# A change to a kernel

A Trainium2 kernel in raw Bass. Each change is traced through the code before it is run; then its result is given, and at the end why.

## The inputs

From the reference program:

~~~python
kernel_name = 'mk_conv_seq_d2_conv_nhwc512_r4_3c9ce2'
~~~

The reference program's inputs, by name, type and shape:

~~~text
x: float32 [4, 32, 32, 128]
L0_conv_attn_mask: float32 [16, 64, 64]
L0_conv_norm1_g: float32 [128]
L0_conv_norm1_b: float32 [128]
L0_conv_qkv_w: float32 [384, 128]
L0_conv_qkv_b: float32 [384]
L0_conv_proj_w: float32 [128, 128]
L0_conv_proj_b: float32 [128]
L0_conv_norm2_g: float32 [128]
L0_conv_norm2_b: float32 [128]
L0_conv_fc1_w: float32 [1024, 128]
L0_conv_fc1_b: float32 [1024]
L0_conv_fc2_w: float32 [128, 512]
L0_conv_fc2_b: float32 [128]
L1_conv_Wq: float32 [128, 16]
L1_conv_bq: float32 [16]
L1_conv_Wk: float32 [128, 16]
L1_conv_bk: float32 [16]
L1_conv_Wv: float32 [128, 128]
L1_conv_bv: float32 [128]
L1_conv_gamma: float32 [1]
~~~

## The kernel

This version passes the check below. Parts that the changes do not touch are left out, as marked.

~~~python
from contextlib import ExitStack
import concourse.bass as bass
import numpy as np
from concourse import mybir
F32 = mybir.dt.float32
F16 = mybir.dt.float16
BF16 = mybir.dt.bfloat16
ALU = mybir.AluOpType
ACT = mybir.ActivationFunctionType
AX = mybir.AxisListType
B, H, W, DIM = 4, 32, 32, 128
WIN, SHIFT = 8, 4
HEADS, HD = 16, 8
NWIN = (H // WIN) * (W // WIN)
WTOK = WIN * WIN
PAIRS = NWIN * B // 2
# ... lines 17 to 20 left out
HIDDEN = 4 * DIM
HBLK = HIDDEN // 128
CQK = DIM // 8
NB = H * W
BT = NB // 128
# ... lines 26 to 28 left out
ROWS = 32
HP = HEADS // 2
MAXROW = 3 * HD
def at(start, size):
    return bass.ds(start, size)
def build(nc, t):
    ctx = ExitStack()
    with ctx:
        def sb(name, shape, dt=F32):
            return ctx.enter_context(nc.sbuf_tensor(name, shape, dt))
        def sem(name):
            return ctx.enter_context(nc.semaphore(name))
        qkv_w = sb("qkv_w", [128, 3 * DIM])
        qkv_b = sb("qkv_b", [33, 3 * DIM])
        g1b1 = sb("g1b1", [128, 4])
        w_scaled = sb("w_scaled", [128, 2 * HIDDEN])
        qkv_w16 = sb("qkv_w16", [128, 2, 3 * DIM], F16)
        qkv_b16 = sb("qkv_b16", [33, 3 * DIM], F16)
        sel33 = sb("sel33", [33, 128], F16)
        rope = sb("rope", [128, 2, 2, HD])
        ident = sb("ident", [128, 128])
        ident16 = sb("ident16", [128, 128], F16)
        identb = sb("identb", [128, 128], BF16)
        proj_w = sb("proj_w", [64, 2, DIM])
        proj_b = sb("proj_b", [128, DIM])
        fc1_w = sb("fc1_w", [128, 2 * HIDDEN])
        fc1_w16 = sb("fc1_w16", [128, 2, 2 * HIDDEN], F16)
        fc1_b = sb("fc1_b", [128, 2 * HBLK])
        fc1_bias = sb("fc1_bias", [128, 2 * HBLK])
        fc2_w = sb("fc2_w", [128, HBLK, DIM])
        fc2_ws = sb("fc2_ws", [128, HBLK, DIM])
# ... lines 60 to 62 left out
        wv = sb("wv", [128, DIM])
        ln_const = sb("ln_const", [128, 3, TPC])
        ones = sb("ones", [128, 128])
        mask_f = sb("mask_f", [128, 2, NWIN, WTOK])
        mask16 = sb("mask16", [128, 3, 2, NWIN, WTOK], BF16)
        mask_max = sb("mask_max", [128, 2, NWIN])
        mask_any = sb("mask_any", [128, 2, NWIN])
        x_all = sb("x_all", [128, PAIRS, DIM])
        a_all = sb("a_all", [128, PAIRS, 2, HP, HD])
        until_mlp = ExitStack()
        xn_all = until_mlp.enter_context(nc.sbuf_tensor("xn_all", [128, CHUNKS, 2, TPC, 128], F16))
        v_hi = until_mlp.enter_context(nc.sbuf_tensor("v_hi", [128, PAIRS, HP, 2, 2, HD + 1], F16))
        v_lo = until_mlp.enter_context(nc.sbuf_tensor("v_lo", [128, PAIRS, HP, 2, 2, HD + 1], F16))
        ps = ctx.enter_context(nc.psum_tensor("ps", [128, 8, 512], F32))
        loaded = sem("loaded")
        x_loaded = [sem(f"x_loaded{c}") for c in range(CHUNKS)]
        prep_dve = sem("prep_dve")
        prep_pe = sem("prep_pe")
        prep_pool = sem("prep_pool")
        ln_stats = sem("ln_stats")
        ln_pool = sem("ln_pool")
        ln_rstd = sem("ln_rstd")
        ln_norm = sem("ln_norm")
        ln_hi = sem("ln_hi")
        ln_lo = sem("ln_lo")
        ln_turned = sem("ln_turned")
        ln_ready = sem("ln_ready")
        qkv_done = sem("qkv_done")
        rope_done = sem("rope_done")
        vhi_done = sem("vhi_done")
        vlo_done = sem("vlo_done")
        r_done = sem("r_done")
        hi_done = sem("hi_done")
# ... lines 96 to 101 stand in the diff
        mlo_done = sem("mlo_done")
        t2_done = sem("t2_done")
        q2_ready = sem("q2_ready")
        st_done = sem("st_done")
        exp_done = sem("exp_done")
        phi_done = sem("phi_done")
        plo_done = sem("plo_done")
        pv_done = sem("pv_done")
        rec_done = sem("rec_done")
        norm_done = sem("norm_done")
        def wait(eng, s, value):
            if not isinstance(value, int) or value > 0:
                eng.wait_ge(s, value)
        N_LOADS = 20
        with ExitStack() as st:
            def tmp(name, shape, dt=F32):
                return st.enter_context(nc.sbuf_tensor(name, shape, dt))
            stats = tmp("stats", [128, 2, TPC, 6])
            mv = tmp("mv", [128, 2, TPC, 2])
            veps = tmp("veps", [128, 2, TPC])
# ... lines 122 to 125 left out
            xh = tmp("xh", [128, 2, CHUNK], F16)
            xl = tmp("xl", [128, 2, CHUNK], F16)
            mrest = tmp("mrest", [128, 2, NWIN, WTOK])
            with nc.Block() as block:
                @block.sync
                def _(sp):
                    for c in range(CHUNKS):
                        sp.dma_start(x_all[:, TPC * c:TPC * c + TPC, :],
                                     t["x"][:, TPC * c:TPC * c + TPC, :]).then_inc(x_loaded[c], 16)
                        if c == 0:
                            for dst, name in ((qkv_w, "qkv_w"), (qkv_b, "qkv_b"), (g1b1, "g1b1"), (ident16, "ident16"),
                                              (ident, "ident"), (sel33, "sel33")):
                                sp.dma_start(dst[:], t[name]).then_inc(loaded, 16)
                    for dst, name in ((rope, "rope"), (mask_f, "mask"), (identb, "identb"), (proj_w, "proj_w"),
# ... lines 140 to 142 left out
                        sp.dma_start(dst[:], t[name]).then_inc(loaded, 16)
                @block.vector
                def _(dve):
                    def norm(c):
# ... lines 147 to 150 left out
                        for k in range(TPC):
                            last = dve.tensor_scalar(xn[:, c % 2, 128 * k:128 * k + 128], x_all[:, TPC * c + k, :],
                                                     rstd[:, c % 2, k:k + 1], nmr[:, c % 2, k:k + 1], ALU.mult, ALU.add)
                        last.then_inc(ln_norm, 1)
                    def ready(c):
                        dve.wait_ge(ln_turned, c + 1)
                        dve.tensor_copy(xn_all[:, c].rearrange("p s t q -> p (s t q)"),
                                        ps[:, c % 2, :].bitcast(F16)).then_inc(ln_ready, 1)
# ... lines 159 to 175 left out
                    dve.tensor_scalar(w_scaled[:, 0:3 * DIM], qkv_w[:], g1b1[:, 0:1], WSCALE, ALU.mult, ALU.mult)\
                        .then_inc(prep_dve, 1)
                    dve.wait_ge(prep_dve, 1)
                    dve.tensor_copy(qkv_w16[:, 0, :], w_scaled[:, 0:3 * DIM]).then_inc(prep_dve, 1)
# ... lines 180 to 202 left out
                    dve.tensor_tensor(fc1_bias[:], ps[:, 3, 0:2 * HBLK], fc1_b[:], ALU.add).then_inc(prep_dve, 1)
# ... lines 204 to 206 left out
                    dve.tensor_scalar(fc2_ws[:], fc2_w[:], 1.0 / WSCALE, None, ALU.mult).then_inc(prep_dve, 1)
                    m = mask_f[:]
                    dve.tensor_copy(mask16[:, 0], m).then_inc(prep_dve, 1)
                    dve.wait_ge(prep_dve, 13)
                    dve.tensor_tensor(mrest[:], m, mask16[:, 0], ALU.subtract).then_inc(prep_dve, 1)
                    dve.wait_ge(prep_dve, 14)
                    dve.tensor_copy(mask16[:, 1], mrest[:]).then_inc(prep_dve, 1)
                    dve.wait_ge(prep_dve, 15)
                    dve.tensor_tensor(mask16[:, 2], mrest[:], mask16[:, 1], ALU.subtract).then_inc(prep_dve, 1)
                    for part in range(2):
                        dve.tensor_reduce(mask_max[:, part, :], mask16[:, part, 0], AX.X, ALU.max,
                                          apply_absolute_value=True).then_inc(prep_dve, 1)
                @block.gpsimd
                def _(pool):
                    pool.wait_ge(loaded, 16 * N_LOADS)
                    for c in range(CHUNKS):
# ... lines 223 to 225 left out
                        pool.tensor_tensor(veps[:, c % 2, :], mv[:, c % 2, :, 1], ln_const[:, 1, :], ALU.add)\
                            .then_inc(ln_pool, 1)
                        pool.tensor_tensor(nmean[:, c % 2, :], mv[:, c % 2, :, 0], ln_const[:, 2, :], ALU.mult)\
# ... lines 229 to 233 left out
                        pool.tensor_tensor(nmr[:, c % 2, :], nmean[:, c % 2, :], rstd[:, c % 2, :], ALU.mult)\
# ... lines 235 to 238 left out
                        pool.tensor_tensor(xl[:, c % 2, :], xn[:, c % 2, :], xh[:, c % 2, :], ALU.subtract)\
                            .then_inc(ln_lo, 1)
                    pool.wait_ge(prep_dve, 18)
                    pool.partition_all_reduce(mask_any[:].rearrange("p a w -> p (a w)"),
                                              mask_max[:].rearrange("p a w -> p (a w)"), 128,
                                              bass.bass_isa.ReduceOp.max).then_inc(prep_pool, 1)
                    pool.memset(v_hi[:], 0.0).then_inc(prep_pool, 1)
                    pool.memset(v_lo[:], 0.0).then_inc(prep_pool, 1)
                    pool.wait_ge(prep_pool, 3)
                    for e in range(2):
                        pool.memset(v_hi[64 * e:64 * e + 64, :, :, e, :, HD:HD + 1], WSCALE).then_inc(prep_pool, 1)
                @block.scalar
                def _(act):
                    for c in range(CHUNKS):
# ... lines 253 to 256 left out
                        act.activation(xh[:, c % 2, :], xn[:, c % 2, :], ACT.Copy).then_inc(ln_hi, 1)
                @block.tensor
                def _(pe):
                    pe.wait_ge(loaded, 16 * N_LOADS)
                    for c in range(CHUNKS):
                        pe.wait_ge(ln_lo, c + 1)
                        if c >= 2:
                            pe.wait_ge(ln_ready, c - 1)
                        out = ps[:, c % 2, :].bitcast(F16).rearrange("p (s t q) -> p s t q", s=2, t=TPC)
                        for s, src in enumerate((xh, xl)):
                            for k in range(TPC):
                                last = pe.transpose(out[:, s, k, :], src[:, c % 2, 128 * k:128 * k + 128], ident16[:])
                        last.then_inc(ln_turned, 1)
                    pe.matmul(ps[0:33, 2, 0:3 * DIM], g1b1[:, 1:2].broadcast_to([128, 33]), qkv_w[:], start=True,
                              stop=True).then_inc(prep_pe, 1)
                    for k in range(2 * HBLK):
                        last = pe.matmul(ps[:, 3, k:k + 1], fc1_w[:, 128 * k:128 * k + 128], g1b1[:, 3:4],
                                         start=True, stop=True)
                    last.then_inc(prep_pe, 1)
        with ExitStack() as st:
            def tmp(name, shape, dt=F32):
                return st.enter_context(nc.sbuf_tensor(name, shape, dt))
            ta = tmp("ta", [128, 2, 2, HEADS, HD])
            tb = tmp("tb", [128, 2, 2, HEADS, HD])
            rot = tmp("rot", [128, 2, 2, HEADS, HD])
# ... lines 282 to 295 stand in the diff
                for n in range(FIRST, LOOP_FROM):
                    body(n, n // 2, n % 2)
                with eng.Fori(LOOP_FROM // 2, LOOP_TO // 2) as it:
                    for u in range(2):
                        body(it * 2 + u, it, u)
                for n in range(LOOP_TO, LAST + 1):
# ... lines 302 to 423 stand in the diff
                            lo = q_rows[:, u, :, MAXROW + 1]
                            dve.tensor_scalar(hi, mx[:, u, :], -1.0 / MSCALE, None, ALU.mult).then_inc(mhi_done, 1)
# ... lines 426 to 524 stand in the diff
        until_mlp.close()
        x2_all = sb("x2_all", [128, B, NWIN, WTOK])
        a_ready = sem("a_ready")
        a_turned = sem("a_turned")
        at_act = sem("at_act")
        at_dve = sem("at_dve")
        xb_ready = sem("xb_ready")
        prj_done = sem("prj_done")
        x1_ready = sem("x1_ready")
        l2_stats = sem("l2_stats")
        l2_pool = sem("l2_pool")
        l2_rstd = sem("l2_rstd")
        l2_norm = sem("l2_norm")
        l2_hi = sem("l2_hi")
        l2_lo = sem("l2_lo")
        l2_turned = sem("l2_turned")
        l2_ready = sem("l2_ready")
        gate_done = sem("gate_done")
        up_done = sem("up_done")
# ... lines 544 to 548 left out
        with ExitStack() as st:
            def tmp(name, shape, dt=F32):
                return st.enter_context(nc.sbuf_tensor(name, shape, dt))
            a_s = tmp("a_s", [128, 2, TPC, 2, 64])
            a_t = tmp("a_t", [64, 2, 2, 2 * TPC, 64])
            xb = tmp("xb", [128, 2, TPC, DIM])
            x1 = tmp("x1", [128, 2, TPC, DIM])
# ... lines 556 to 562 left out
            yh = tmp("yh", [128, 2, CHUNK], F16)
            yl = tmp("yl", [128, 2, CHUNK], F16)
            y_t = tmp("y_t", [128, 2, 2, CHUNK], F16)
# ... lines 566 to 568 left out
            def steps(eng, body):
                body(0, 0, True, False)
                body(1, 1, True, True)
                with eng.Fori(1, CHUNKS // 2) as it:
                    for u in range(2):
                        body(it * 2 + u, u, True, True)
                body(CHUNKS, 0, False, True)
            with nc.Block() as block:
                @block.gpsimd
                def _(pool):
                    pool.wait_ge(norm_done, PAIRS)
                    def body(c, u, front, back):
                        if not front:
                            return
                        wait(pool, a_turned, c - 1)
                        pool.tensor_copy(a_s[:, u].rearrange("p t e d -> p (t e d)"),
                                         a_all[:, at(c * TPC, TPC)].rearrange("p t e h d -> p (t e h d)"))\
                            .then_inc(a_ready, 1)
                        wait(pool, x1_ready, c - 1)
                        pool.tensor_tensor(xb[:, u], x_all[:, at(c * TPC, TPC)],
                                           proj_b[:].unsqueeze(1).broadcast_to([128, TPC, DIM]), ALU.add).then_inc(xb_ready, 1)
                        pool.wait_ge(l2_stats, c * 2 + 2)
                        wait(pool, l2_norm, c - 1)
                        pool.tensor_tensor(veps[:, u, :], mv[:, u, :, 1], ln_const[:, 1, :], ALU.add).then_inc(l2_pool, 1)
                        pool.tensor_tensor(nmean[:, u, :], mv[:, u, :, 0], ln_const[:, 2, :], ALU.mult).then_inc(l2_pool, 1)
# ... lines 594 to 596 left out
                        pool.tensor_tensor(nmr[:, u, :], nmean[:, u, :], rstd[:, u, :], ALU.mult).then_inc(l2_rstd, 1)
                        pool.wait_ge(l2_hi, c + 1)
                        wait(pool, l2_turned, c - 1)
                        pool.tensor_tensor(yl[:, u, :], yn[:, u, :], yh[:, u, :], ALU.subtract).then_inc(l2_lo, 1)
                    steps(pool, body)
                @block.tensor
                def _(pe):
                    pe.wait_ge(norm_done, PAIRS)
# ... lines 605 to 609 left out
                    def fc2(c, k):
                        pe.wait_ge(h_done, c * HBLK + k + 1)
                        pe.matmul(ps[:, 7, :], fc2_ws[:, k, :], hid[:, k % 2, :], start=(k == 0), stop=False,
                                  skip_group_check=True).then_inc(h_used, 1)
                    def body(c, u, front, back):
                        if front:
                            pe.wait_ge(a_ready, c + 1)
                            wait(pe, at_act, c)
                            wait(pe, at_dve, c)
                            for k in range(2 * TPC):
                                last = pe.matmul(ps[0:64, k // 4, 128 * (k % 4):128 * (k % 4) + 128],
                                                 a_s[:, u, k // 2, k % 2, :], ident[:], start=(k % 4 == 0), stop=True,
                                                 skip_group_check=True)
                            last.then_inc(a_turned, 1)
                        if back:
                            b = c - 1
                            v = 1 - u
                            for k in range(HBLK):
                                if k == 0:
                                    pe.wait_ge(l2_ready, b + 1)
                                wait(pe, silu_done, b * HBLK + (k - 1) if not isinstance(b, int) or b * HBLK + k > 1 else 0)
                                fc1(b, v, HBLK + k, 3 + 2 * (k % 2), gate_done)
                                wait(pe, h_done, b * HBLK + (k - 1) if not isinstance(b, int) or b * HBLK + k > 1 else 0)
                                fc1(b, v, k, 4 + 2 * (k % 2), up_done)
                                if k == 1:
                                    wait(pe, x2_done, b)
                                if k >= 1:
                                    fc2(b, k - 1)
                        if front:
                            pe.wait_ge(at_act, c + 1)
                            pe.wait_ge(at_dve, c + 1)
                            wait(pe, l2_ready, c)
                            for k in range(TPC):
                                for r in range(2):
                                    last = pe.matmul(ps[:, 2, 128 * k:128 * k + 128],
                                                     a_t[:, u, r, 2 * k:2 * k + 2, :],
                                                     proj_w[:, r, :], start=(k == 0 and r == 0), stop=(r == 1),
                                                     skip_group_check=True)
# ... lines 648 to 665 left out
                def _(dve):
                    def body(c, u, front, back):
                        if front:
                            dve.wait_ge(a_turned, c + 1)
                            wait(dve, prj_done, c - 1)
                            dve.tensor_copy(a_t[:, u, :, 0:TPC, :], ps[0:64, 0, :].rearrange("p (k r q) -> p r k q", r=2, q=64))\
                                .then_inc(at_dve, 1)
                        if back:
                            b = c - 1
                            for k in range(HBLK):
# ... lines 676 to 679 left out
                                dve.scalar_tensor_tensor(out=hid[:, k % 2, :], in0=ps[:, 4 + 2 * (k % 2), :],
                                                         scalar=fc1_bias[:, k:k + 1], in1=sg[:, k % 2, :], op0=ALU.add,
                                                         op1=ALU.mult).then_inc(h_done, 1)
                        if front:
                            dve.wait_ge(prj_done, c + 1)
                            dve.wait_ge(xb_ready, c + 1)
                            wait(dve, mlp_done, c - 1)
                            dve.tensor_tensor(x1[:, u].rearrange("p t q -> p (t q)"), ps[:, 2, :],
                                              xb[:, u].rearrange("p t q -> p (t q)"), ALU.add).then_inc(x1_ready, 1)
                            dve.wait_ge(x1_ready, c + 1)
                            wait(dve, l2_rstd, c - 1)
# ... lines 691 to 699 left out
                            wait(dve, l2_lo, c - 1)
# ... lines 701 to 709 left out
                def _(act):
                    def body(c, u, front, back):
                        if front:
                            act.wait_ge(a_turned, c + 1)
                            wait(act, prj_done, c - 1)
                            act.activation(a_t[:, u, :, TPC:2 * TPC, :],
                                           ps[0:64, 1, :].rearrange("p (k r q) -> p r k q", r=2, q=64), ACT.Copy).then_inc(at_act, 1)
# ... lines 717 to 725 left out
                        if front:
                            act.wait_ge(l2_norm, c + 1)
                            wait(act, l2_turned, c - 1)
                            act.activation(yh[:, u, :], yn[:, u, :], ACT.Copy).then_inc(l2_hi, 1)
# ... lines 730 to 759 left out
        with ExitStack() as st:
            def tmp(name, shape, dt=F32):
                return st.enter_context(nc.sbuf_tensor(name, shape, dt))
            xs = tmp("xs", [128, NB])
# ... lines 764 to 768 left out
            mx = tmp("mx4", [128, BT])
# ... lines 770 to 779 left out
            with nc.Block() as block:
                @block.gpsimd
                def _(pool):
# ... lines 783 to 790 left out
                    def body(b, it, u):
                        pool.wait_ge(o_ready, b + 1)
                        pool.tensor_copy(xs[:], x2_all[:, at(b, 1)].rearrange("p a w q -> p (a w q)")).then_inc(xs_ready, 1)
# ... lines 794 to 801 left out
                def _(pe):
                    pe.wait_ge(pads_set, 4)
                    def body(b, it, u):
# ... lines 805 to 810 left out
                        for n in range(BT):
                            last = pe.matmul(ps[:, 4 + n // 4, 128 * (n % 4):128 * (n % 4) + 128],
                                             xs[:, 128 * n:128 * n + 128], wv[:], start=(n % 4 == 0), stop=True,
                                             skip_group_check=True)
# ... lines 815 to 854 left out
                def _(dve):
                    def body(b, it, u):
                        for k, rows in ((0, f_rows), (1, g_rows)):
# ... lines 858 to 860 left out
                            dve.scalar_tensor_tensor(out=rows[0:64, :], in0=fgh[:, k, :], scalar=fg_b[:, 2 + k:3 + k],
                                                     in1=fg[:, k, :], op0=ALU.mult, op1=ALU.add).then_inc(fg_ready, 1)
# ... lines 863 to 870 left out
                        dve.tensor_scalar(mtmp[96:97, :], m96, -1.0 / MSCALE, None, ALU.mult).then_inc(mrow_tmp, 1)
                        dve.tensor_scalar(f_rows[64:65, :], m64, -1.0 / MSCALE, None, ALU.mult).then_inc(mrow_ready, 1)
                        dve.wait_ge(mrow_tmp, b + 1)
                        dve.scalar_tensor_tensor(out=f_rows[96:97, :], in0=m96, scalar=-1.0 / MSCALE,
                                                 in1=mtmp[96:97, :], op0=ALU.mult, op1=ALU.subtract)\
# ... lines 876 to 879 left out
                        dve.reciprocal(rden[:], ps[:, 0:2, :].rearrange("p a b -> p (a b)")).then_inc(rden_done, 1)
                        dve.wait_ge(rden_done, b + 1)
                        dve.wait_ge(pv4_done, b * BT + BT)
                        dve.tensor_tensor(o4[:], ps[:, 2:4, :].rearrange("p a b -> p (a b)"), rden[:], ALU.mult)\
                            .then_inc(scaled_done, 1)
                        dve.wait_ge(scaled_done, b * 2 + 1)
                        dve.tensor_scalar(rden[:], o4[:], cols[:, 2:3], cols[:, 1:2], ALU.add, ALU.mult)\
                            .then_inc(scaled_done, 1)
                        dve.wait_ge(scaled_done, b * 2 + 2)
                        dve.wait_ge(stored[u], it * 16 + 16)
                        dve.tensor_tensor(ob[:, u, :], rden[:], xs[:], ALU.add).then_inc(o_ready, 1)
                    batches(dve, body)
                @block.scalar
                def _(act):
                    def body(b, it, u):
# ... lines 895 to 899 left out
                        act.activation(val[:].rearrange("p n d -> p (n d)"), ps[:, 4:6, :].rearrange("p a b -> p (a b)"),
                                       ACT.Copy).then_inc(v_ready, 1)
                        for m in range(BT):
# ... lines 903 to 906 left out
                            act.activation(e4[:, m % 3, :], ps[:, 4 + 2 * (m % 2):6 + 2 * (m % 2), :]
                                           .rearrange("p a b -> p (a b)"), ACT.Exp).then_inc(exp4_done, 1)
                    batches(act, body)
                @block.sync
                def _(sp):
                    for u in range(2):
                        sp.sem_inc(stored[u], 16)
                    def body(b, it, u):
                        sp.wait_ge(o_ready, b + 2)
                        sp.dma_start(t["out"][at(b, 1)].rearrange("a p n -> (a p) n"), ob[:, u, :]).then_inc(stored[u], 16)
# ... lines 917 to 919 left out
def _rope_tables():
    d1 = HD // 4
    inv = (10000.0 ** (-(np.arange(d1, dtype=np.float32) / d1))).astype(np.float32)
    pos = np.arange(WIN, dtype=np.float32)
    ang = pos[:, None] * inv
    rows = np.broadcast_to(ang[:, None, :], (WIN, WIN, d1)).reshape(WTOK, d1)
    cols = np.broadcast_to(ang[None, :, :], (WIN, WIN, d1)).reshape(WTOK, d1)
    a = np.concatenate([rows, cols], 1).astype(np.float32)
    cos, sin = np.cos(a), np.sin(a)
    c = np.concatenate([cos, cos], 1)
    s = np.concatenate([sin, -sin], 1)
    table = np.stack([c, s]) / WSCALE
    both = np.stack([table * HD ** -0.5, table], 2)
    both = np.concatenate([both, both], 1)
    return np.ascontiguousarray(both.transpose(1, 0, 2, 3)).astype(np.float32)
def kernel(**inputs):
    import concourse.bacc as bacc
    from concourse.bass_utils import run_bass_kernel_spmd
    def a(name):
        return np.asarray(inputs[name])
    def L0(name):
        return a("L0_conv_" + name)
    def L1(name):
        return a("L1_conv_" + name)
# ... lines 944 to 952 stand in the diff
    fc1_b = L0("fc1_b").reshape(2 * HBLK, 128).T
    zero = np.zeros(DIM, np.float32)
    lo_f = np.repeat(np.array([0, 0, -1, -1], np.float32), CQK)
    lo_g = np.repeat(np.array([0, -1, 0, -1], np.float32), CQK)
    sel = np.zeros((33, 128), np.float16)
    sel[0], sel[32] = 1, 1
    data = {
        "x": x.transpose(1, 0, 2),
        "qkv_w": qkv_w.T,
        "qkv_b": np.broadcast_to(qkv_b, (33, 3 * DIM)),
        "g1b1": np.stack([L0("norm1_g"), L0("norm1_b"), L0("norm2_g"), L0("norm2_b")], 1),
        "ident16": np.eye(128, dtype=np.float16),
        "ident": np.eye(128, dtype=np.float32),
        "sel33": sel,
        "rope": _rope_tables(),
        "mask": np.concatenate([both, both], 0),
        "identb": np.eye(128, dtype=np.float32).astype(mybir.dt.np(mybir.dt.bfloat16)),
        "proj_w": proj,
        "proj_b": np.broadcast_to(L0("proj_b"), (128, DIM)),
        "fc1_w": L0("fc1_w").T,
        "fc1_b": fc1_b,
        "fc2_w": L0("fc2_w").T.reshape(HBLK, 128, DIM).transpose(1, 0, 2),
        "cols": np.stack([L0("fc2_b"), np.broadcast_to(L1("gamma"), (DIM,)), L1("bv"), zero], 1),
        "fg_w": np.stack([np.tile(L1("Wq"), (1, 4)), np.tile(L1("Wk"), (1, 4))], 1),
        "fg_b": np.stack([np.tile(L1("bq"), 4), np.tile(L1("bk"), 4), lo_f, lo_g], 1),
        "wv": L1("Wv"),
        "ln_const": np.broadcast_to(np.array([-0.5, EPS, -1], np.float32)[:, None], (128, 3, TPC)),
        "ones": np.ones((128, 128), np.float32),
# ... lines 981 to 983 left out
    for name, v in data.items():
        v = np.ascontiguousarray(v)
        arrays["in_" + name] = v
        t[name] = nc.dram_tensor("in_" + name, v.shape, mybir.dt.from_np(v.dtype), kind="ExternalInput").ap()
    t["out"] = nc.dram_tensor("out", (B, DIM, NB), F32, kind="ExternalOutput").ap()
    build(nc, t)
    got = run_bass_kernel_spmd(nc, [arrays], core_ids=[0]).results[0]["out"]
    y = np.asarray(got).reshape(B, DIM, nh, nw, WIN, WIN).transpose(0, 2, 4, 3, 5, 1).reshape(B, H, W, DIM)
    return np.roll(y, (SHIFT, SHIFT), (1, 2))
~~~

## The check

Each version is built for the chip and then run in the instruction-level simulator with its race detector on. The run must end, and the outputs must be finite and agree with the reference within bounds. A version can fail by a data race, a semaphore race, a deadlock, NaN or inf, wrong values, a read of memory that it has not written, or a refusal by the build. The simulator fills memory that was never written with NaN and refuses most reads of bytes that still belong to an earlier tile. The race detector takes semaphore waits and drains, with what follows from them, as order. Queue order serves between TensorE's matmuls and transposes, except in the row-tile case below; on another engine it does not order a compute instruction's write after an earlier compute instruction's read, whatever the distance. It also counts as data races, when nothing orders them, two engines on one PSUM bank and 32-partition quadrant, reads included; two matmuls from different row tiles of one tiling mode into one bank and quadrant; and two Pool instructions in which different Q7 cores both read or both write the same 16 partitions, the cores being counted from each operand's start partition. A wait on an engine's compute instruction covers its earlier compute instructions. Most reads of SBUF or PSUM bytes last written under another tensor's name are refused, padding included.

## Change 1, to the kernel above

~~~diff
--- before.py
+++ after.py
@@ -96,6 +96,7 @@
         lo_done = sem("lo_done")
         t1_done = sem("t1_done")
         qk_ready = sem("qk_ready")
+        ka_ready = sem("ka_ready")
         s_done = sem("s_done")
         max_done = sem("max_done")
         mhi_done = sem("mhi_done")
@@ -282,14 +283,19 @@
             q_rows = tmp("q_rows", [128, 2, HEADS, ROWS], F16)
             k_rows = tmp("k_rows", [128, 2, HEADS, ROWS], F16)
             q_t = tmp("q_t", [128, 2, 4, 128], F16)
-            k_t = tmp("k_t", [128, 2, 4, 128], F16)
+            k_t = tmp("k_t", [128, 2, 4, 4, 128], F16)
             q_t2 = tmp("q_t2", [128, 2, 4, 128], F16)
             mx = tmp("mx", [128, 2, HEADS])
-            e_buf = tmp("e_buf", [128, 2, 4, 256])
-            p_hi = tmp("p_hi", [128, 2, 4, 256], F16)
-            p_lo = tmp("p_lo", [128, 2, 4, 256], F16)
-            rec = tmp("rec", [128, 2, 2, 4, 2])
+            e_buf = tmp("e_buf", [128, 2, HEADS, WTOK])
+            p_hi = tmp("p_hi", [128, 2, HEADS, WTOK], F16)
+            p_lo = tmp("p_lo", [128, 2, HEADS, WTOK], F16)
+            rec = tmp("rec", [128, 2, HP, 2])
             rows_set = st.enter_context(nc.semaphore("rows_set"))
+            S_BANK, ST_BANK, QKV_BANK, T1_BANK, T2_BANK, PV_BANK = 0, 2, 4, 5, 6, 7
+            qkv_ps = ps[:, QKV_BANK, :]
+            t1_ps = ps[:, T1_BANK, :].bitcast(F16).rearrange("p (a c q) -> p a c q", a=2, c=4)
+            t2_ps = ps[:, T2_BANK, 0:256].bitcast(F16).rearrange("p (c q) -> p c q", c=4)
+            pv_ps = ps[:, PV_BANK, 0:HP * 4 * (HD + 1)].rearrange("p (h e r d) -> p h e r d", h=HP, e=2, r=2)
             FIRST, LAST = -2, PAIRS + 1
             LOOP_FROM, LOOP_TO = 4, PAIRS - 2
             def steps(eng, body):
@@ -302,122 +308,109 @@
                     body(n, n // 2, n % 2)
             def valid(n, lag):
                 return not isinstance(n, int) or 0 <= n - lag < PAIRS
-            def qk_bank(u):
-                return ps[:, 0, 256:512]
+            def turned_keys(copy, u, groups):
+                for j in groups:
+                    rows = slice(ROWS * j, ROWS * j + ROWS)
+                    last = copy(k_t[rows, u, j], t1_ps[rows, 1])
+                return last
             with nc.Block() as block:
                 @block.tensor
                 def _(pe):
                     pe.wait_ge(ln_ready, CHUNKS)
                     pe.wait_ge(prep_dve, 18)
                     pe.wait_ge(prep_pool, 5)
-                    pe.wait_ge(rows_set, 3)
-                    def project(i, it, u):
-                        c, k = it // 2 if isinstance(it, int) else None, None
-                        first = True
-                        for xs, ws in ((0, 0), (0, 1), (1, 0)):
-                            x = tokens(i, xs)
-                            pe.matmul(ps[:, 0, 256:512], x, qkv_w16[:, ws, 0:256], start=first, stop=False,
-                                      skip_group_check=True)
-                            pe.matmul(ps[:, 1, 256:384], x, qkv_w16[:, ws, 256:384], start=first, stop=False,
-                                      skip_group_check=True)
-                            first = False
-                        pe.matmul(ps[:, 0, 256:512], sel33[:], qkv_b16[:, 0:256], start=False, stop=True,
-                                  skip_group_check=True)
-                        pe.matmul(ps[:, 1, 256:384], sel33[:], qkv_b16[:, 256:384], start=False, stop=True,
-                                  skip_group_check=True).then_inc(qkv_done, 1)
+                    pe.wait_ge(rows_set, 4)
                     def tokens(i, s):
                         if isinstance(i, int):
                             return xn_all[:, i // TPC, s, i % TPC, :]
                         return xn_flat[:, at((i // TPC) * (2 * CHUNK) + (i % TPC) * 128 + s * CHUNK, 128)]
                     xn_flat = xn_all[:].rearrange("p c s t q -> p (c s t q)")
-                    def add_mask(out_bank, w, side, part):
-                        for j in range(4):
-                            mm = mask16[:, part, side, at(w, 1), :].broadcast_to([128, 4, WTOK])
-                            pe.matmul(ps[:, out_bank + j, 0:256].rearrange("p (c k) -> p c k", c=4),
-                                      identb[:], mm, start=False, stop=False, skip_group_check=True)
-                    def scores(out_bank, left, right, w, side, depth):
-                        def heads(c):
-                            for j in range(4):
+                    def project(i):
+                        for n, (xs, ws) in enumerate(((0, 0), (0, 1), (1, 0))):
+                            pe.matmul(qkv_ps[:, 0:3 * DIM], tokens(i, xs), qkv_w16[:, ws, :], start=(n == 0), stop=False)
+                        pe.matmul(qkv_ps[:, 0:3 * DIM], sel33[:], qkv_b16[:], start=False, stop=True)\
+                            .then_inc(qkv_done, 1)
+                    def add_mask(bank, w, side, part):
+                        for b in range(2):
+                            mm = mask16[:, part, side, at(w, 1), :].broadcast_to([128, 8, WTOK])
+                            pe.matmul(ps[:, bank + b, :].rearrange("p (h k) -> p h k", h=8), identb[:], mm,
+                                      start=False, stop=False, skip_group_check=True)
+                    def any_part(part, w):
+                        return pe.value_load(mask_any[0:1, part, at(w, 1)].bitcast(mybir.dt.int32))
+                    def scores(bank, left, right, w, side):
+                        def heads(hs):
+                            for h in hs:
                                 for e in range(2):
                                     last = pe.matmul(
-                                        ps[64 * e:64 * e + 64, out_bank + j, 64 * c:64 * c + 64],
-                                        left[ROWS * j:ROWS * j + depth, c, 64 * e:64 * e + 64],
-                                        right[ROWS * j:ROWS * j + depth, c, 64 * e:64 * e + 64],
-                                        start=(c == 0), stop=(c == 3), skip_group_check=True)
+                                        ps[64 * e:64 * e + 64, bank + h // 8, WTOK * (h % 8):WTOK * (h % 8) + WTOK],
+                                        left(h, e), right(h, e), start=(h % 8 == 0), stop=(h >= HEADS - 2),
+                                        skip_group_check=True)
                             return last
-                        for c in range(3):
-                            heads(c)
+                        heads(range(HEADS - 2))
                         with pe.If(any_part(0, w) > 0):
-                            add_mask(out_bank, w, side, 0)
+                            add_mask(bank, w, side, 0)
                             with pe.If(any_part(1, w) > 0):
-                                add_mask(out_bank, w, side, 1)
-                                add_mask(out_bank, w, side, 2)
-                        return heads(3)
-                    def any_part(part, w):
-                        return pe.value_load(mask_any[0:1, part, at(w, 1)].bitcast(mybir.dt.int32))
+                                add_mask(bank, w, side, 1)
+                                add_mask(bank, w, side, 2)
+                        return heads(range(HEADS - 2, HEADS))
+                    def turn(out, rows):
+                        for c in range(4):
+                            last = pe.transpose(out[:, c, :], rows[:, 4 * c:4 * c + 4, :].rearrange("p h r -> p (h r)"),
+                                                ident16[:])
+                        return last
                     def body(n, it, u):
+                        v = 1 - u
+                        def queries(buf, par):
+                            return lambda h, e: buf[:, par, h // 4, 64 * e:64 * e + 64]
+                        def keys(par):
+                            return lambda h, e: k_t[:, par, h % 4, h // 4, 64 * e:64 * e + 64]
                         if valid(n, 0):
                             wait(pe, qk_ready, n + 1)
+                            wait(pe, ka_ready, n + 1)
                             wait(pe, max_done, n)
-                            if valid(n, -1):
-                                wait(pe, rope_done, n + 2)
-                                wait(pe, vlo_done, n + 2)
-                            scores(0, q_t[:, u], k_t[:, u], it, 0, MAXROW).then_inc(s_done, 1)
+                            scores(S_BANK, queries(q_t, u), keys(u), it, 0).then_inc(s_done, 1)
+                        if valid(n, -2):
+                            wait(pe, rope_done, n + 2)
+                            wait(pe, vlo_done, n + 2)
+                            project(n + 2)
                         if valid(n, 1):
                             wait(pe, q2_ready, n)
                             wait(pe, exp_done, n - 1)
-                            wait(pe, norm_done, n - 2)
-                            scores(4, k_t[:, 1 - u], q_t2[:, 1 - u], it if u else it - 1, 1, ROWS).then_inc(st_done, 1)
-                        if valid(n, -2):
-                            if valid(n, 0):
-                                wait(pe, max_done, n + 1)
-                            else:
-                                wait(pe, rope_done, n + 2)
-                                wait(pe, vlo_done, n + 2)
-                            project(n + 2, it + 1, u)
+                            scores(ST_BANK, keys(v), queries(q_t2, v), it if u else it - 1, 1).then_inc(st_done, 1)
                         if valid(n, -1):
                             wait(pe, lo_done, n + 2)
-                            if valid(n, 0):
-                                wait(pe, max_done, n + 1)
-                            for c in range(4):
-                                pe.transpose(ps[:, 2, 256:512].bitcast(F16)[:, 128 * c:128 * c + 128],
-                                             q_rows[:, 1 - u, 4 * c:4 * c + 4, :].rearrange("p h r -> p (h r)"), ident16[:])
-                                last = pe.transpose(ps[:, 3, 256:512].bitcast(F16)[:, 128 * c:128 * c + 128],
-                                                    k_rows[:, 1 - u, 4 * c:4 * c + 4, :].rearrange("p h r -> p (h r)"), ident16[:])
-                            last.then_inc(t1_done, 1)
+                            wait(pe, qk_ready, n + 1)
+                            wait(pe, ka_ready, n + 1)
+                            turn(t1_ps[:, 0], q_rows[:, v])
+                            turn(t1_ps[:, 1], k_rows[:, v]).then_inc(t1_done, 1)
                         if valid(n, 0):
                             wait(pe, mlo_done, n + 1)
-                            wait(pe, exp_done, n)
-                            for c in range(4):
-                                last = pe.transpose(ps[:, 4, 256:512].bitcast(F16)[:, 128 * c:128 * c + 128],
-                                                    q_rows[:, u, 4 * c:4 * c + 4, :].rearrange("p h r -> p (h r)"), ident16[:])
-                            last.then_inc(t2_done, 1)
+                            wait(pe, q2_ready, n)
+                            turn(t2_ps, q_rows[:, u]).then_inc(t2_done, 1)
                         if valid(n, 2):
                             i = n - 2
                             wait(pe, plo_done, n - 1)
-                            if valid(n, 1):
-                                wait(pe, exp_done, n)
-                            else:
-                                wait(pe, norm_done, n - 2)
+                            wait(pe, norm_done, n - 2)
                             for hp in range(HP):
-                                j, m = hp // 2, hp % 2
-                                out = ps[:, 5 + hp // 4, 256 + 36 * (hp % 4):256 + 36 * (hp % 4) + 36]
-                                for k, (p, v) in enumerate(((p_hi, v_hi), (p_hi, v_lo), (p_lo, v_hi))):
-                                    last = pe.matmul(out, p[:, u, j, 128 * m:128 * m + 128],
-                                                     v[:, at(i, 1), hp].rearrange("p a e r d -> p (a e r d)"),
-                                                     start=(k == 0 and hp % 4 == 0), stop=(k == 2), skip_group_check=True)
+                                out = pv_ps[:, hp].rearrange("p e r d -> p (e r d)")
+                                for k, (p, w) in enumerate(((p_hi, v_hi), (p_hi, v_lo), (p_lo, v_hi))):
+                                    last = pe.matmul(out, p[:, u, 2 * hp:2 * hp + 2, :].rearrange("p h q -> p (h q)"),
+                                                     w[:, at(i, 1), hp].rearrange("p a e r d -> p (a e r d)"),
+                                                     start=(k == 0 and hp == 0), stop=(k == 2), skip_group_check=True)
                             last.then_inc(pv_done, 1)
                     steps(pe, body)
                 @block.vector
                 def _(dve):
+                    dve.memset(k_t[:].bitcast(F32), 0.0).then_inc(rows_set, 1)
                     dve.memset(q_rows[:], 0.0).then_inc(rows_set, 1)
                     dve.memset(k_rows[:], 0.0).then_inc(rows_set, 1)
-                    dve.wait_ge(rows_set, 2)
+                    dve.wait_ge(rows_set, 3)
                     dve.memset(k_rows[:, :, :, MAXROW:MAXROW + 2], MSCALE).then_inc(rows_set, 1)
                     def body(n, it, u):
+                        v = 1 - u
                         if valid(n, 0):
                             dve.wait_ge(s_done, n + 1)
-                            dve.tensor_reduce(mx[:, u, :], ps[:, 0:4, 0:256].rearrange("p j (c k) -> p c j k", c=4),
+                            dve.tensor_reduce(mx[:, u, :], ps[:, S_BANK:S_BANK + 2, :].rearrange("p b (h k) -> p (b h) k", h=8),
                                               AX.X, ALU.max).then_inc(max_done, 1)
                             dve.wait_ge(max_done, n + 1)
                             hi = q_rows[:, u, :, MAXROW]
@@ -426,99 +419,101 @@
                             dve.wait_ge(mhi_done, n + 1)
                             dve.scalar_tensor_tensor(out=lo, in0=mx[:, u, :], scalar=-1.0 / MSCALE, in1=hi,
                                                      op0=ALU.mult, op1=ALU.subtract).then_inc(mlo_done, 1)
+                        if valid(n, -1):
+                            dve.wait_ge(t1_done, n + 2)
+                            turned_keys(dve.tensor_copy, v, (0, 1))
+                            dve.tensor_copy(q_t[:, v], t1_ps[:, 0]).then_inc(qk_ready, 1)
                         if valid(n, -2):
                             dve.wait_ge(qkv_done, n + 3)
                             wait(dve, r_done, n + 1)
-                            x = ps[:, 0, 256:512].rearrange("p (a h d) -> p a h d", a=2, h=HEADS)
+                            x = qkv_ps[:, 0:2 * DIM].rearrange("p (a h d) -> p a h d", a=2, h=HEADS)
                             for dst, k in ((ta, 0), (tb, 1)):
-                                for a in range(2):
-                                    last = dve.tensor_tensor(dst[:, u, a], x[:, a],
-                                                             rope[:, k, a:a + 1, :].broadcast_to([128, HEADS, HD]), ALU.mult)
+                                last = dve.tensor_tensor(dst[:, u], x,
+                                                         rope[:, k].unsqueeze(2).broadcast_to([128, 2, HEADS, HD]), ALU.mult)
                             last.then_inc(rope_done, 1)
+                        if valid(n, 2):
+                            i = n - 2
+                            dve.wait_ge(pv_done, n - 1)
+                            for r in range(2):
+                                rows = slice(64 * r, 64 * r + 64)
+                                last = dve.reciprocal(rec[rows, u], pv_ps[rows, :, :, r, HD])
+                            last.then_inc(rec_done, 1)
+                            dve.wait_ge(rec_done, n - 1)
+                            for r in range(2):
+                                rows = slice(64 * r, 64 * r + 64)
+                                last = dve.tensor_tensor(
+                                    a_all[rows, at(i, 1)].rearrange("p a e h d -> p h (a e) d"),
+                                    pv_ps[rows, :, :, r, 0:HD],
+                                    rec[rows, u].unsqueeze(3).broadcast_to([64, HP, 2, HD]), ALU.mult)
+                            last.then_inc(norm_done, 1)
+                        if valid(n, -2):
                             dve.wait_ge(vhi_done, n + 3)
                             for e in range(2):
                                 rows = slice(64 * e, 64 * e + 64)
                                 last = dve.tensor_tensor(
                                     v_lo[rows, at(n + 2, 1), :, e, :, 0:HD].rearrange("p a h r d -> p (a h) r d"),
-                                    ps[rows, 1, 256:384].rearrange("p (r h d) -> p h r d", r=2, d=HD),
+                                    qkv_ps[rows, 2 * DIM:3 * DIM].rearrange("p (h r d) -> p h r d", r=2, d=HD),
                                     v_hi[rows, at(n + 2, 1), :, e, :, 0:HD].rearrange("p a h r d -> p (a h) r d"),
                                     ALU.subtract)
                             last.then_inc(vlo_done, 1)
-                        if valid(n, -1):
-                            dve.wait_ge(t1_done, n + 2)
-                            dve.tensor_copy(q_t[:, 1 - u].rearrange("p c q -> p (c q)"), ps[:, 2, 256:512].bitcast(F16))
-                            dve.tensor_copy(k_t[:, 1 - u].rearrange("p c q -> p (c q)"), ps[:, 3, 256:512].bitcast(F16))\
-                                .then_inc(qk_ready, 1)
-                        if valid(n, 2):
-                            i = n - 2
-                            dve.wait_ge(pv_done, n - 1)
-                            o = ps[:, 5:7, 256:400].rearrange("p b (h e r d) -> p b h e r d", h=4, e=2, r=2)
-                            for r in range(2):
-                                rows = slice(64 * r, 64 * r + 64)
-                                last = dve.reciprocal(rec[rows, u], o[rows, :, :, :, r, HD])
-                            last.then_inc(rec_done, 1)
-                            dve.wait_ge(rec_done, n - 1)
-                            for r in range(2):
-                                rows = slice(64 * r, 64 * r + 64)
-                                for b in range(2):
-                                    last = dve.tensor_tensor(
-                                        a_all[rows, at(i, 1), :, 4 * b:4 * b + 4, :].rearrange("p a e h d -> p h (a e) d"),
-                                        o[rows, b, :, :, r, 0:HD],
-                                        rec[rows, u, b, :, :].unsqueeze(3).broadcast_to([64, 4, 2, HD]), ALU.mult)
-                            last.then_inc(norm_done, 1)
                     steps(dve, body)
                 @block.scalar
                 def _(act):
-                    act.wait_ge(rows_set, 3)
+                    act.wait_ge(rows_set, 4)
                     act.wait_ge(prep_pool, 5)
+                    def copy(out, in_):
+                        return act.activation(out, in_, ACT.Copy)
                     def body(n, it, u):
+                        v = 1 - u
                         if valid(n, 1):
                             act.wait_ge(st_done, n)
                             wait(act, plo_done, n - 2)
-                            act.activation(e_buf[:, 1 - u], ps[:, 4:8, 0:256], ACT.Exp).then_inc(exp_done, 1)
+                            act.activation(e_buf[:, v], ps[:, ST_BANK:ST_BANK + 2, :].rearrange("p b (h q) -> p (b h) q", h=8),
+                                           ACT.Exp).then_inc(exp_done, 1)
                         if valid(n, -2):
-                            act.wait_ge(qkv_done, n + 3)
+                            act.wait_ge(rope_done, n + 3)
                             for e in range(2):
                                 rows = slice(64 * e, 64 * e + 64)
-                                last = act.activation(
-                                    v_hi[rows, at(n + 2, 1), :, e, :, 0:HD].rearrange("p a h r d -> p (a h) r d"),
-                                    ps[rows, 1, 256:384].rearrange("p (r h d) -> p h r d", r=2, d=HD),
-                                    ACT.Copy)
+                                last = copy(v_hi[rows, at(n + 2, 1), :, e, :, 0:HD].rearrange("p a h r d -> p (a h) r d"),
+                                            qkv_ps[rows, 2 * DIM:3 * DIM].rearrange("p (h r d) -> p h r d", r=2, d=HD))
                             last.then_inc(vhi_done, 1)
+                        if valid(n, -1):
+                            act.wait_ge(qk_ready, n + 2)
+                            turned_keys(copy, v, (2, 3)).then_inc(ka_ready, 1)
                         if valid(n, 1):
                             act.wait_ge(exp_done, n)
                             wait(act, pv_done, n - 2)
-                            act.activation(p_hi[:, 1 - u], e_buf[:, 1 - u], ACT.Copy).then_inc(phi_done, 1)
+                            copy(p_hi[:, v], e_buf[:, v]).then_inc(phi_done, 1)
                         if valid(n, 0):
                             act.wait_ge(t2_done, n + 1)
-                            act.activation(q_t2[:, u].rearrange("p c q -> p (c q)"), ps[:, 4, 256:512].bitcast(F16),
-                                           ACT.Copy).then_inc(q2_ready, 1)
+                            copy(q_t2[:, u], t2_ps).then_inc(q2_ready, 1)
                         if valid(n, -2):
                             act.wait_ge(r_done, n + 3)
-                            act.activation(q_rows[:, u, :, 0:16].rearrange("p h (r d) -> p h r d", r=2),
-                                           rot[:, u, 0].unsqueeze(2).broadcast_to([128, HEADS, 2, HD]), ACT.Copy)
-                            act.activation(k_rows[:, u].rearrange("p h (r d) -> p h r d", d=HD)[:, :, 0:3:2, :],
-                                           rot[:, u, 1].unsqueeze(2).broadcast_to([128, HEADS, 2, HD]), ACT.Copy)\
-                                .then_inc(hi_done, 1)
+                            copy(q_rows[:, u, :, 0:16].rearrange("p h (r d) -> p h r d", r=2),
+                                 rot[:, u, 0].unsqueeze(2).broadcast_to([128, HEADS, 2, HD]))
+                            copy(k_rows[:, u].rearrange("p h (r d) -> p h r d", d=HD)[:, :, 0:3:2, :],
+                                 rot[:, u, 1].unsqueeze(2).broadcast_to([128, HEADS, 2, HD])).then_inc(hi_done, 1)
                     steps(act, body)
                 @block.gpsimd
                 def _(pool):
+                    pool.wait_ge(rows_set, 4)
                     def body(n, it, u):
+                        v = 1 - u
                         if valid(n, -2):
                             pool.wait_ge(rope_done, n + 3)
                             wait(pool, hi_done, n + 1)
-                            last = pool.tensor_tensor(
+                            pool.tensor_tensor(
                                 rot[:, u].rearrange("p a h (s d) -> p (a h) s d", s=2),
                                 ta[:, u].rearrange("p a h (s d) -> p (a h) s d", s=2),
-                                tb[:, u].rearrange("p a h (s d) -> p (a h) s d", s=2)[:, :, ::-1, :], ALU.add)
-                            last.then_inc(r_done, 1)
+                                tb[:, u].rearrange("p a h (s d) -> p (a h) s d", s=2)[:, :, ::-1, :], ALU.add)\
+                                .then_inc(r_done, 1)
                         if valid(n, 1):
                             pool.wait_ge(phi_done, n)
-                            pool.tensor_tensor(p_lo[:, 1 - u], e_buf[:, 1 - u], p_hi[:, 1 - u], ALU.subtract)\
-                                .then_inc(plo_done, 1)
+                            pool.tensor_tensor(p_lo[:, v], e_buf[:, v], p_hi[:, v], ALU.subtract).then_inc(plo_done, 1)
                         if valid(n, -2):
                             pool.wait_ge(hi_done, n + 3)
                             pool.tensor_tensor(q_rows[:, u, :, 16:24], rot[:, u, 0], q_rows[:, u, :, 0:8], ALU.subtract)
+                            pool.memset(q_rows[:, u, :, MAXROW:MAXROW + 2], 0.0)
                             pool.tensor_tensor(k_rows[:, u, :, 8:16], rot[:, u, 1], k_rows[:, u, :, 0:8], ALU.subtract)\
                                 .then_inc(lo_done, 1)
                     steps(pool, body)
@@ -944,9 +939,8 @@
     x = np.roll(a("x"), (-SHIFT, -SHIFT), (1, 2))
     nh, nw = H // WIN, W // WIN
     x = x.reshape(B, nh, WIN, nw, WIN, DIM).transpose(1, 3, 0, 2, 4, 5).reshape(PAIRS, 2 * WTOK, DIM)
-    ch = np.arange(DIM).reshape(2, 2, 4, HD).transpose(1, 2, 0, 3).reshape(DIM)
-    order = np.concatenate([np.arange(2 * DIM), 2 * DIM + ch])
-    qkv_w, qkv_b = L0("qkv_w")[order], L0("qkv_b")[order]
+    ch = np.arange(DIM).reshape(HP, 2, HD).transpose(1, 0, 2).reshape(DIM)
+    qkv_w, qkv_b = L0("qkv_w"), L0("qkv_b")
     proj = L0("proj_w")[:, ch].T.reshape(2, 64, DIM).transpose(1, 0, 2)
     mask = L0("attn_mask")
     both = np.stack([mask.transpose(1, 0, 2), mask.transpose(2, 0, 1)], 1)
~~~

### Trace

1. The diff, hunk by hunk.
 - New semaphore `ka_ready`.
 - `k_t` becomes [128, 2, 4, 4, 128]. `e_buf`, `p_hi` and `p_lo` are indexed by head, and `rec` is [128, 2, HP, 2].
 - Bank names: S 0-1, ST 2-3, qkv 4, t1 5, t2 6, PV 7.
 - `turned_keys` copies each 32-partition group into its own `k_t` plane.
 - PE: `rows_set` waits for 4, projection is one 384-column group, scores contract over 128 partitions, and the stages are reordered with new waits.
 - DVE: memset of `k_t`, reduce over banks 0-1, t1 copies moved up, PV normalisation placed before `v_lo`.
 - ACT: `v_hi` waits on `rope_done`, and it copies key groups 2 and 3.
 - Pool: `rows_set` wait and a memset of the max rows of `q_rows`.
 - Host: natural qkv order and a new `ch`.

2. Head mapping. `turn` puts head h, row r at partition 32*(h%4)+r of chunk h//4. Queries use chunk `h // 4`, and keys use `k_t[:, par, h % 4, h // 4, ...]`. For h=6 the plane is 2 and the chunk 1, and only partitions 64-95 of that plane hold keys. The rest must be zero. `dve.memset(k_t[:].bitcast(F32), 0.0)` zeroes it, and later copies write only `k_t[rows, u, j]`. The contraction is therefore exact, and no NaN meets a zero.

3. Does full depth pull the max rows into S? `k_rows` holds MSCALE in rows 24 and 25. The new `pool.memset(q_rows[:, u, :, MAXROW:MAXROW + 2], 0.0)` makes the query side 0 before the t1 transpose. It sits before the `lo_done` instruction on Pool, and a wait on that covers it. For ST, `q_t2` comes from `q_rows` after `mlo_done`, so the subtraction enters there.

4. Can that memset erase the max of pair n before t2 reads it? In body n Pool waits `hi_done, n + 3`. ACT issues that copy after `act.wait_ge(t2_done, n + 1)`, and PE issued t2 after `mlo_done, n + 1`. The memset follows both. The later DVE write for pair n+2 waits `s_done`, behind `qk_ready`, `t1_done` and `lo_done`. Ordered both ways.

5. Written bits in scores. h=0 and h=8 start for e=0 and for e=1, each clearing its own two quadrants. The mask matmul covers 8*64=512 columns, one bank. Heads 14 and 15 are still clear, so the mask overwrites there and sets the bits, and the last heads add. Without a mask they overwrite. Bank S_BANK gets no `stop=True`; the Trainium skill gives `last_mm` no observable effect, and `skip_group_check=True` stands on these calls. All operands span 128 partitions, so no row tiles meet; the two e halves are column tiles on disjoint quadrants.

6. Bank sizes: qkv 384*4=1536 B; t1 2*4*128 f16=2048 B; t2 1024 B; PV 8*36*4=1152 B. Each fits one bank. In PV one start at hp=0 clears the bank, later hp columns overwrite and then add.

7. Bank 5 has two readers. DVE copies groups 0 and 1 and then `q_t`, all covered by `qk_ready`. ACT waits `qk_ready, n + 2` and reads groups 2 and 3. The next PE write waits `qk_ready` and `ka_ready` at n+1, the counts for pair n. Closed in both directions.

8. Bank 4: DVE rope reads, ACT waits `rope_done, n + 3`, DVE `v_lo` waits `vhi_done, n + 3`, and PE waits `vlo_done, n + 2` before the next project. PV work between them uses bank 7. No overlap.

9. Other banks. S waits `max_done, n`; ST waits `exp_done, n - 1` (pair n-2); t2 waits `q2_ready, n` (pair n-1); PV waits `norm_done, n - 2` (pair n-3). Each is exactly the previous tenant. The removed cross-waits guarded banks that were shared before and are now separate.

10. SBUF reuse. `k_t[:, v]` is rewritten in body n for pair n+1, while ST of pair n-1 reads it in the same body. PE issues ST before t1, and DVE waits `t1_done, n + 2`, which covers ST. ACT follows through `qk_ready`. `q_t2[:, u]` was last read in body n-1, before t2. `p_hi` waits `pv_done, n - 2`. `e_buf` waits `plo_done, n - 2`, which implies the ACT copy finished too.

11. Same-engine reuse. Does Pool's new `rot` write follow its own read from body n-2? `rope_done, n + 3` follows `qkv_done`, and PE's project follows S(n), behind `qk_ready, n + 1`, `t1_done` and `lo_done, n + 1`. Yes. DVE `mx` reuse rests on t2(n-2) having waited `mlo_done`; `rec` rests on `norm_done` through `pv_done`. `ta` and `tb` wait `r_done, n + 1`.

12. Deadlock, first trips. Body -2: project(0), rope, then `v_hi`/`r`, hi, lo and `v_lo`. Body -1: PE waits `rope_done` 1 and `vlo_done` 1, does project(1), then t1(0) on `lo_done` 1. DVE copies, ACT takes `qk_ready` 1. Body 0: S(0) waits `qk_ready` 1 and `ka_ready` 1.
 A middle body, n=10: project(12) needs `vlo_done` 12, the end of DVE body 9. That needs `pv_done` 8 and `vhi_done` 12, both produced in body 9 with no need of body 10. ST(9) needs `q2_ready` 10 from ACT body 9, and t1(11) needs `lo_done` 12 from Pool body 9.
 Last: n=33 runs only PV(31) with `plo_done` 32, then `norm_done` reaches 32, the count the next block waits for. No cycle appears.

13. `rows_set`: three memsets, a wait for 3, then the fourth; PE, ACT and Pool wait 4. Counts agree.

14. V and output order. Natural channels give head 2hp+r, matched by `"p (h r d) -> p h r d"`. PV output partition is 64r+q, and `pv_ps[rows, :, :, r, ...]` picks that r. `a_all` holds (e, hp, d). `ch` gives (r, hp, d), so `proj_w[:, r, :]` matches the 64 rows for r. Rope broadcasting [128,2,1,8] to [128,2,16,8] matches x.

15. Legality. Copies start at 0, 32, 64 and 96 with 32 partitions. Pool touches SBUF only. `v_lo` and the norm take one PSUM input each. `k_t` grows 6 KiB; the visible tensors total about 171 KiB, far from 208. The single qkv group has start first and stop last.

16. No fault is found. The riskiest new access is ACT's read of t1 quadrants 2 and 3 beside DVE's reads of that bank, closed by `act.wait_ge(qk_ready, n + 2)`. Next comes the memset of the max rows, closed by `hi_done` behind `t2_done`. The forecast is a pass, with residual risk in builder checks.

Verdict before the run: it passes the check (chance of passing: 88 in 100).

### Result

The version passed the check.

## Why change 1 passed

A near version failed with a data race:

~~~text
RaceCondition: Single-core race (core 0)
WRITE(k_t) without proper synchronization with prior op READ(k_t) which is PE instruction #182, but this WRITE is only synchronized with PE instructions through #181.
Prior Instruction I-670 :  PE Matmult wait:S[q2_ready]>=1 out=[dt.float32@ps_set+1024:[[4096, 64], [1, 64]]] in=[dt.float16@q_t2_set:[[1024, 128], [1, 64]], dt.float16@k_t_set:[[4096, 128], [1, 64]]] start_tensor_calc=True stop_tensor_calc=False tile_size=(128, 64) tile_position=(0, 0) 
Current Instruction I-2074 : DVE TensorCopy wait:S[t1_done]>=3 out=[dt.float16@k_t_set:[[4096, 32], [1, 512]]] in=[dt.float16@ps_set+5632:[[8192, 32], [1, 512]]] 
~~~

From that version to this one:

~~~diff
--- before.py
+++ after.py
@@ -374,4 +374,8 @@
                             wait(pe, vlo_done, n + 2)
                             project(n + 2)
+                        if valid(n, 1):
+                            wait(pe, q2_ready, n)
+                            wait(pe, exp_done, n - 1)
+                            scores(ST_BANK, keys(v), queries(q_t2, v), it if u else it - 1, 1).then_inc(st_done, 1)
                         if valid(n, -1):
                             wait(pe, lo_done, n + 2)
@@ -380,8 +384,4 @@
                             turn(t1_ps[:, 0], q_rows[:, v])
                             turn(t1_ps[:, 1], k_rows[:, v]).then_inc(t1_done, 1)
-                        if valid(n, 1):
-                            wait(pe, q2_ready, n)
-                            wait(pe, exp_done, n - 1)
-                            scores(ST_BANK, keys(v), queries(q_t2, v), it if u else it - 1, 1).then_inc(st_done, 1)
                         if valid(n, 0):
                             wait(pe, mlo_done, n + 1)
~~~

The easiest place to break is the two-slot reuse of `k_t`. In body n the PE reads `k_t[:, v]` for ST of pair n-1, and `turned_keys(dve.tensor_copy, v, (0, 1))` overwrites the same slot with pair n+1. Before that write DVE waits `t1_done, n + 2`. A wait on a PE instruction covers the PE's earlier ones (the check's rule), so it protects ST only if ST is issued before t1.

The passing code issues `scores(ST_BANK, keys(v), ...)` first, then `turn(t1_ps[:, 1], k_rows[:, v]).then_inc(t1_done, 1)`.

The near version placed ST after t1, and its message names the pair at n = 1. I-670 is an ST matmul waiting `q2_ready` >= 1 and writing `ps_set+1024`, which is bank 2. I-2074 is a DVE copy waiting `t1_done` >= 3, from `ps_set+5632`, the key half of bank 5, into a `k_t` group of 32 partitions. That wait reaches PE #181, while the read is #182. Only the order of the two blocks differs.

The ACT copies of groups 2 and 3 come after `act.wait_ge(st_done, n)` in the same body, so they follow ST in either version. DVE has no such wait and depends on the PE order alone.

On a chip. No chip run of this version is shown, and a pass in the simulator leaves that open.

The trace in hindsight. The forecast was right. Step 10 decided it: "PE issues ST before t1, and DVE waits `t1_done, n + 2`, which covers ST". The near run shows exactly that order to be necessary.

Step 15 has a false figure: "about 171 KiB". The printed tensors live in the attention block come to 171,776 bytes, about 168 KiB, with one left-out group not counted. The conclusion on space stands.

Step 16 ranked ACT's read of bank 5 as the riskiest access; the only fault a run shows is in the `k_t` slot that step 10 closed. The pass settles the doubt about builder checks for this build. The sum in step 15 leaves out the unprinted tensors.

To carry over. When stages on the PE queue are reordered around a two-slot buffer, check that the last reader of the old slot is issued before the instruction whose semaphore releases the overwriting engine, and check each writing engine's waits separately.
